# A change to a kernel

A Trainium2 kernel in raw Bass. Each change is traced through the code before it is run; then its result is given, and at the end why.

## The inputs

From the reference program:

~~~python
kernel_name = 'mk_audio_tower_d1_tok_audfeat1024_r4_69e794'
~~~

The reference program's inputs, by name, type and shape:

~~~text
x: float32 [32, 750, 256]
L0_tok_h0: float32 [8]
L0_attn_Wk: float32 [256, 256]
L0_attn_Wr: float32 [256, 256]
L0_attn_Wo: float32 [256, 256]
L0_attn_time_decay: float32 [256]
L0_attn_time_first: float32 [256]
L0_ffn_router_w: float32 [256, 8]
L0_ffn_router_b: float32 [8]
L0_ffn_W1: float32 [8, 256, 1024]
L0_ffn_b1: float32 [8, 1024]
L0_ffn_W2: float32 [8, 1024, 256]
L0_ffn_b2: float32 [8, 256]
~~~

## The kernel

This version passes the check below. Parts that the changes do not touch are left out, as marked.

~~~python
from contextlib import ExitStack
import concourse.bass as bass
from concourse import mybir
ALU = mybir.AluOpType
ACT = mybir.ActivationFunctionType
F32 = mybir.dt.float32
F32R = mybir.dt.float32r
BF16 = mybir.dt.bfloat16
I32 = mybir.dt.int32
U32 = mybir.dt.uint32
AX = mybir.AxisListType
P = 128
B, T_IN, C = 32, 750, 256
TAPS = 8
T_MID = (T_IN + TAPS - 1) // 2
T = (T_MID + TAPS - 1) // 2
LEFT = TAPS - 2
NTOK = B * T
PAIRS = B // 2
HC = C // P
SEQ = 2 * HC
TP = T + 1
REST = T - P
K_FIRST = (4 * (P - 1) + 4) // P
K_REST = -(-(T_IN - (4 * P - 3 * LEFT)) // P)
STARTS = [P * n for n in range(K_FIRST)] + [T_IN - P * (K_REST - n) for n in range(K_REST)]
NKI = len(STARTS)
assert K_FIRST * P > 4 * (P - 1) + 3 and STARTS[K_FIRST] <= 4 * P - 3 * LEFT
HALVES = [[s for s in range(K_FIRST) if P * s <= 4 * (o + REST - 1) + 3 and P * (s + 1) > 4 * o - 3 * LEFT] for o in (0, REST)]
HALF_N = max(len(b) for b in HALVES)
assert P == 2 * REST
KM, NKM = 126, 3
PAIR_TOK = 2 * T
E, FF = 8, 1024
FC = FF // P
TS, TH = 512, 256
R, RH = TS // P, TH // P
NB = 2 * NTOK // TS
NS = 7
MAXT = NTOK // TS
REG = NTOK + TS
NT = NB + NS
NC = NT + 1
ROW = C + 3
LIST = E * REG + TS
NOGRP, NOGRP_H = E * REG // R, E * REG // RH
WROW = 2 * FF + FC * C + FC
W2AT, B1AT = 2 * FF, 2 * FF + FC * C
NEG = -1e38
EPS = 1e-5
EMAX = 2.0 ** 54
CAP = 2.0 ** 55
BEFORE = -30.0
BAND1, BAND2 = 2 * P + 2 * KM + LEFT, 4 * KM + 2 * T
TAP0 = P + 2 * (KM - 1)
TAPR = LEFT + KM - 1 + 2 * KM
ROW1, ROW2 = BAND1 + 2 * (KM - 1), BAND2 + KM - 1
class Pair:
    def __init__(self, g, s):
        self.g, self.s = g, s
    def at(self, per_pair, more=0):
        return self.g * (2 * per_pair) + (per_pair * self.s + more)
    def first(self):
        return isinstance(self.g, int) and self.g == 0 and self.s == 0
    def last(self):
        return isinstance(self.g, int) and 2 * self.g + self.s == PAIRS - 1
    def slot_at(self, per_use, more=0):
        return self.g * per_use + more
STEPS = 5
class Tables:
    def __init__(self, nc, ctx):
        def sb(name, shape, dt=F32):
            return ctx.enter_context(nc.sbuf_tensor(name, shape, dt))
# ... lines 74 to 80 left out
    def pairs(i):
        return [Pair((i - lag) // 2, (i - lag) % 2) if 0 <= i - lag < PAIRS else None for lag in range(STEPS)]
# ... lines 83 to 90 left out
def tokens_to_experts(nc, x, taps, taps_down, wkT, wrT, woT, decay, first, rw, rb, out, rows, lists, tables):
    ctx = ExitStack()
    def sb(name, shape, dt=F32):
        return ctx.enter_context(nc.sbuf_tensor(name, shape, dt))
    def ps(name, n=1):
        return ctx.enter_context(nc.psum_tensor(name, [P, 512 * n], F32))
    def sem(name):
        return ctx.enter_context(nc.semaphore(name))
    with ctx:
        wk, wr, wo = sb("wk", [P, HC, C]), sb("wr", [P, HC, C]), sb("wo", [P, HC, C])
        rws, rbs = sb("rws", [P, HC, E]), sb("rbs", [P, E])
        dec, u = sb("dec", [P, HC]), sb("u", [P, HC])
        w, nw = sb("w", [P, HC]), sb("nw", [P, HC])
        wseq = sb("wseq", [P, SEQ, TP])
        diag = sb("diag", [P, P], I32)
        band1, band2 = sb("band1", [P, BAND1]), sb("band2", [P, BAND2])
        ident = tables.ident
        before, ones = sb("before", [P, P], BF16), sb("ones", [P, P], BF16)
        filt = sb("filt", [P, K_FIRST, P])
        filt_rest = sb("filt_rest", [P, K_REST, REST])
        eid_i, eid = sb("eid_i", [P, E], I32), sb("eid", [P, E])
        reg_i = sb("reg_i", [P, E], I32)
        ends = sb("region_ends", [P, E])
        tok_i, tok = sb("tok_i", [P, 4], I32), sb("tok", [P, 3])
        c_eps = sb("c_eps", [P, 1])
        c_one, c_before = sb("c_one", [P, SEQ, 1]), sb("c_before", [P, SEQ, 1])
        zrow, nobody = sb("zrow", [P, R * C]), sb("nobody", [P, LIST // P], U32)
        xin = sb("xin", [P, 2, 2, NKI, C])
        h = sb("h", [P, 3 * PAIRS, C])
        st1, st2 = sb("st1", [P, 3, 6]), sb("st2", [P, 3, 6])
        mv1, mv2 = sb("mv1", [P, 3, 2]), sb("mv2", [P, 3, 2])
        lv1, rs1, nb1 = (sb(n, [P, 3]) for n in ("lv1", "rs1", "nb1"))
        lv2, rs2, nb2 = (sb(n, [P, 3]) for n in ("lv2", "rs2", "nb2"))
        xn = sb("xn", [P, 3, C])
        xnT = sb("xnT", [P, HC, PAIR_TOK])
        kpad = sb("kpad", [P, 2, SEQ, TP])
        v, er = sb("v", [P, 2, SEQ, TP]), sb("er", [P, SEQ, T])
        pp = sb("pp", [P, SEQ, TP])
        dl = sb("dl", [P, SEQ, T])
        dist = sb("dist", [P, 2, SEQ, T])
        es, e2sv = sb("es", [P, 2, SEQ, TP]), sb("e2sv", [P, SEQ, TP])
        e1s, e2s = es[:, 0], es[:, 1]
        ey = sb("ey", [P, SEQ, T])
        sa, sb_ = sb("sa", [P, SEQ, TP]), sb("sbb", [P, SEQ, TP])
        t2, num = sb("t2", [P, SEQ, T]), sb("num", [P, SEQ * T])
        div = sb("div", [P, 2, SEQ * T])
        lnd, inv = sb("lnd", [P, 2, SEQ * T]), sb("inv", [P, 2, SEQ * T])
        oT = sb("oT", [P, HC, 3 * P])
        h1 = sb("h1", [P, 2, 3, C])
        xs = sb("xs", [P, 2, 3, ROW])
        x2T = sb("x2T", [P, HC, 3 * P])
        lg, eq, cand, oh1, lg2, cand2, oh2, place, pl1 = (
            sb(n, [P, 3, E]) for n in ("lg", "eq", "cand", "oh1", "lg2", "cand2", "oh2", "place", "pl1"))
        sel = sb("sel", [P, 3, E], BF16)
        m1, m2, i1, i2, dm, ed, ed1 = (sb(n, [P, 3]) for n in ("m1", "m2", "i1", "i2", "dm", "ed", "ed1"))
        slots, tid = sb("slots", [P, 2, 6], U32), sb("tid", [P, 2, 3], U32)
        jcol_i, jcol, lim_i, part_i, part = tables.jcol_i, tables.jcol, tables.lim_i, tables.part_i, tables.part
        ej, table, e_no = tables.ej, tables.table, eid
        cnt, onesE, full, rem, large, some, little = (
            sb(n, [P, E]) for n in ("cnt", "onesE", "full", "rem", "large", "some", "little"))
        c_large, c_little, g_large, g_little, given = (
            sb(n, [P, E]) for n in ("c_large", "c_little", "g_large", "g_little", "given"))
        n_big, n_half, halves, end_big, end_half = (
            sb(n, [P, E]) for n in ("n_big", "n_half", "halves", "end_big", "end_half"))
        left, left2, sum_full = sb("left", [P, 1]), sb("left2", [P, 1]), sb("sum_full", [P, 1])
        grp_big, grp_half = sb("grp_big", [P, E]), sb("grp_half", [P, E])
        more = sb("more", [P, E, MAXT])
        past, oh, pick = (sb(n, [P, NC, E]) for n in ("past", "oh", "pick"))
        ecl, grp, live, idx_f = (sb(n, [P, NC]) for n in ("ecl", "grp", "live", "idx_f"))
        conv_ps, wo_ps, kr_ps = ps("conv_ps", 2), ps("wo_ps", 2), [ps("kr_ps0"), ps("kr_ps1")]
        tp_ps, cnt_ps = ps("tp_ps"), ps("cnt_ps")
        x2_ps = tp_ps[:, 0:3 * P], wo_ps[:, 512:512 + 3 * P]
        lg_ps = cnt_ps[:, 0:24].rearrange("p (t e) -> p t e", e=E)
        rank_ps, tot_ps = cnt_ps[:, 32:56], cnt_ps[:, 64:72]
        params, loaded, tok_next = sem("params"), sem("loaded"), sem("tok_next")
        stats_seen, slots_seen, sp_seen, act_seen = sem("stats_seen"), sem("slots_seen"), sem("sp_seen"), sem("act_seen")
        tab = sem("tab")
        iotas, consts, bands, filt_done, ready = sem("iotas"), sem("consts"), sem("bands"), sem("filt_done"), sem("ready")
        setup_act, pads = sem("setup_act"), sem("pads")
        seeded = sem("seeded")
        x_loaded = [sem("x_loaded0"), sem("x_loaded1")]
        h1_stored = [sem("h1_stored0"), sem("h1_stored1")]
        rows_stored = [sem("rows_stored0"), sem("rows_stored1")]
        listed = [sem("listed0"), sem("listed1")]
        zeroed = sem("zeroed")
        conv_done, h_taken = sem("conv_done"), sem("h_taken")
        ln1, ln2 = sem("ln1"), sem("ln2")
        rstd1, rstd2 = sem("rstd1"), sem("rstd2")
        xn_ready, t1_done, t1_taken = sem("xn_ready"), sem("t1_done"), sem("t1_taken")
        kr_done, kr_taken, er_ready = sem("kr_done"), sem("kr_taken"), sem("er_ready")
        diffs, clamped, exps, state = sem("diffs"), sem("clamped"), sem("exps"), sem("state")
        inv_ready, o_ready, wo_done = sem("inv_ready"), sem("o_ready"), sem("wo_done")
        xn2_ready, t2T_done, t2T_taken = sem("xn2_ready"), sem("t2T_done"), sem("t2T_taken")
        lg_done, route, gate_exp, rank_done = sem("lg_done"), sem("route"), sem("gate_exp"), sem("rank_done")
        N_LN1, N_LN2, N_DIFF, N_EXP, N_STATE, N_OUT, N_ROUTE = 7, 8, 2, 3, 7, 3, 25
        def tile_of_h(q, t):
            return h[:, bass.ds(q.at(3, t), 1), :].rearrange("p a c -> p (a c)")
        block = ctx.enter_context(nc.Block())
        @block.sync
        def _(sp):
            for dst, src, step in ((band1, taps, 2), (band2, taps_down, 1)):
                sp.dma_start(dst[0:KM, :], bass.AP(src.tensor, src.offset, [[step, KM], [1, dst.shape[1]]])).then_inc(bands, 16)
            sp.dma_start(dec[:, :], decay).then_inc(params, 16)
            sp.dma_start(u[:, :], first).then_inc(params, 16)
            def end_of_waits():
                sp.sem_inc(sp_seen, 1)
            def load(q):
                if not isinstance(q.g, int) or q.g:
                    sp.wait_ge(conv_done, q.at(1, -1))
                    end_of_waits()
                for b in range(2):
                    for lo, n in ((0, K_FIRST), (K_FIRST, K_REST)):
                        src = x[bass.ds(q.at(2, b), 1), STARTS[lo]:STARTS[lo] + n * P, :].rearrange("a (s p) c -> (a p) s c", p=P)
                        sp.dma_start(xin[:, q.s, b, lo:lo + n], src).then_inc(x_loaded[q.s], 16)
            load(Pair(0, 0))
            for dst, src in ((wk, wkT), (wr, wrT), (wo, woT), (rws, rw)):
                sp.dma_start(dst[:, :, :], src.rearrange("(k p) n -> p k n", p=P)).then_inc(loaded, 16)
            sp.dma_start(rbs[:, :], rb.rearrange("(a k) -> a k", a=1).partition_broadcast(P)).then_inc(loaded, 16)
            load(Pair(0, 1))
            sp.wait_ge(pads, 2)
            sp.dma_start(lists.rearrange("(p n) a -> p (n a)", p=P), nobody[:, :]).then_inc(zeroed, 16)
            sp.dma_start(rows[NTOK:NTOK + 1, :], zrow[0:1, 0:ROW]).then_inc(zeroed, 16)
            sp.dma_start(out[NTOK:NTOK + TS, :].rearrange("(p r) c -> p (r c)", p=P),
                         zrow[:, :]).then_inc(zeroed, 16)
            def put(q, dst, src, done):
                seq = dst[bass.ds(q.at(PAIR_TOK), PAIR_TOK), :].rearrange("(b t) c -> b t c", b=2)
                sp.dma_start(seq[:, 0:P, :].rearrange("b t c -> t b c"), src[:, q.s, 0:2, :]).then_inc(done[q.s], 16)
                for b in range(2):
                    sp.dma_start(seq[b, P:T, :], src[b * REST:(b + 1) * REST, q.s, 2, :]).then_inc(done[q.s], 16)
            def body(p0, p1, p2, p3, p4):
                if p3:
                    sp.wait_ge(ln2, p3.at(N_LN2, 1))
                    end_of_waits()
                    put(p3, out, h1, h1_stored)
                if p4:
                    sp.wait_ge(route, p4.at(N_ROUTE, 22))
                    end_of_waits()
                    put(p4, rows, xs, rows_stored)
                if p0 and not (isinstance(p0.g, int) and p0.g == PAIRS // 2 - 1):
                    load(Pair(p0.g + 1, p0.s))
            rounds(sp, body, PAIRS - 2)
            sp.wait_ge(zeroed, 48)
            for s in range(2):
                sp.wait_ge(h1_stored[s], 48 * (PAIRS // 2))
                sp.wait_ge(rows_stored[s], 48 * (PAIRS // 2))
                sp.wait_ge(listed[s], 96 * (PAIRS // 2))
        @block.gpsimd
        def _(pool):
            pool.iota(diag[:, :], [[1, P]], base=0, channel_multiplier=-1).then_inc(iotas, 1)
            pool.iota(eid_i[:, :], [[1, E]], base=0, channel_multiplier=0).then_inc(iotas, 1)
            pool.iota(reg_i[:, :], [[REG, E]], base=0, channel_multiplier=0).then_inc(iotas, 1)
            pool.iota(tok_i[:, 0:2], [[T, 2]], base=0, channel_multiplier=1).then_inc(iotas, 1)
            pool.iota(tok_i[:, 2:4], [[P - REST, 2]], base=P, channel_multiplier=1).then_inc(iotas, 1)
            pool.iota(jcol_i[:, 0:NB], [[1, NB]], base=0, channel_multiplier=0).then_inc(iotas, 1)
            pool.iota(jcol_i[:, NB:NC], [[1, NC - NB]], base=0, channel_multiplier=0).then_inc(iotas, 1)
            pool.iota(lim_i[:, :], [[TS, MAXT]], base=TS, channel_multiplier=0).then_inc(iotas, 1)
            pool.iota(part_i[:, 0:R], [[1, R]], base=0, channel_multiplier=R).then_inc(iotas, 1)
            pool.iota(part_i[:, R:R + 1], [[0, 1]], base=0, channel_multiplier=1).then_inc(iotas, 1)
            pool.memset(zrow[:, :], 0.0).then_inc(pads, 1)
            pool.memset(nobody[:, :], NTOK).then_inc(pads, 1)
            pool.memset(c_eps[:, :], EPS).then_inc(pads, 1)
            pool.memset(es[:, 0, :, 0:1], 0.0).then_inc(pads, 1)
            pool.memset(es[:, 1, :, 0:1], 1.0).then_inc(pads, 1)
            pool.memset(c_one[:, :, :], 1.0).then_inc(pads, 1)
            pool.memset(c_before[:, :, :], BEFORE).then_inc(pads, 1)
            pool.wait_ge(pads, 7)
            def body(p0, p1, p2, p3, p4):
                if p1:
                    pool.wait_ge(kr_taken, p1.at(4, 2))
                    pool.tensor_tensor(kpad[:, p1.s, :, 0:1], kpad[:, p1.s, :, 1:2], c_before[:, :, :], ALU.add).then_inc(seeded, 1)
                    pool.wait_ge(kr_taken, p1.at(4, 4))
                    pool.tensor_tensor(v[:, p1.s, :, 0:1], v[:, p1.s, :, 1:2], c_one[:, :, :], ALU.mult).then_inc(seeded, 1)
                if p4:
                    pool.wait_ge(route, p4.at(N_ROUTE, N_ROUTE))
                    pool.sem_inc(slots_seen, 1)
                    for c in range(6):
                        pool.indirect_dma_start(lists, bass.IndirectOffsetOnAxis(slots[:, p4.s, c:c + 1], 0),
                                                tid[:, p4.s, c % 3:c % 3 + 1], None).then_inc(listed[p4.s], 16)
            pool.wait_ge(zeroed, 48)
            rounds(pool, body)
        @block.scalar
        def _(act):
            act.preload_act_table_set("natural_log_exp_and_others")
            act.wait_ge(params, 32)
            act.activation(nw[:, :], dec[:, :], ACT.Exp).then_inc(setup_act, 1)
            act.wait_ge(consts, 10)
            def body(p0, p1, p2, p3, p4):
                def kr(j):
                    k = j % 2
                    dst = (kpad[:, p1.s, 2 * k:2 * k + 2, 1:TP], v[:, p1.s, 2 * k:2 * k + 2, 1:TP])[j // 2]
                    act.wait_ge(kr_done, p1.at(4, j + 1))
                    act.activation(dst, kr_ps[k][:, 0:PAIR_TOK].rearrange("p (b t) -> p b t", b=2), ACT.Copy).then_inc(kr_taken, 1)
                def root(q, stats, n, at, var, lv, rs, done):
                    act.wait_ge(stats, q.at(n, at))
                    act.activation(lv[:, :], var, ACT.Ln, bias=c_eps[:, 0:1]).then_inc(done, 1)
                    act.wait_ge(done, q.at(2, 1))
                    act.activation(rs[:, :], lv[:, :], ACT.Exp, scale=-0.5).then_inc(done, 1)
                if p1:
                    act.wait_ge(ln1, p1.at(N_LN1, N_LN1))
                    act.wait_ge(t1_done, p1.at(HC))
                    act.sem_inc(act_seen, 1)
                    for t in range(3):
                        act.activation(xn[:, t, :], tile_of_h(p1, t), ACT.Identity,
                                       bias=nb1[:, t:t + 1], scale=rs1[:, t:t + 1]).then_inc(xn_ready, 1)
                if p2:
                    act.wait_ge(state, p2.at(N_STATE))
                    act.wait_ge(diffs, p2.at(N_DIFF, 2))
                    for k in range(HC):
                        a = slice(2 * k, 2 * k + 2)
                        act.activation(ey[:, a, :], dl[:, a, :], ACT.Exp, bias=u[:, k:k + 1]).then_inc(exps, 1)
                    for n, (sign, bias) in enumerate(((1.0, nw), (-1.0, w))):
                        for k in range(HC):
                            a = slice(2 * k, 2 * k + 2)
                            act.activation(dist[:, n, a, :], dl[:, a, :], ACT.Relu, bias=bias[:, k:k + 1], scale=sign).then_inc(clamped, 1)
                if p0:
                    act.wait_ge(conv_done, p0.at(1, 1))
                    act.sem_inc(act_seen, 1)
                    act.activation(h[:, bass.ds(p0.at(3), 3), :], conv_ps[:, 0:3 * C].rearrange("p (t c) -> p t c", c=C),
                                   ACT.Copy).then_inc(h_taken, 1)
                if p1:
                    act.wait_ge(kr_done, p1.at(4))
                    for k in range(HC):
                        act.wait_ge(t1_done, p1.at(HC, k + 1))
                        act.activation(xnT[:, k, :], kr_ps[k][:, 0:PAIR_TOK], ACT.Copy).then_inc(t1_taken, 1)
                if p2:
                    act.wait_ge(clamped, p2.at(4, 4))
                    act.activation(es[:, :, :, 1:TP], dist[:, :, :, :], ACT.Exp, scale=-1.0).then_inc(exps, 1)
                    act.activation(er[:, :, :], v[:, p2.s, :, 1:TP], ACT.Exp, scale=-1.0).then_inc(er_ready, 1)
                if p4:
                    act.wait_ge(route, p4.at(N_ROUTE, 14))
                    act.activation(ed[:, :], dm[:, :], ACT.Exp).then_inc(gate_exp, 1)
                if p1:
                    kr(0)
                    kr(1)
                if p0:
                    root(p0, ln1, N_LN1, 6, mv1[:, :, 1], lv1, rs1, rstd1)
                if p3:
                    root(p3, ln2, N_LN2, 7, mv2[:, :, 1], lv2, rs2, rstd2)
                if p1:
                    kr(2)
                if p3:
                    act.wait_ge(ln2, p3.at(N_LN2, N_LN2))
                    act.wait_ge(rows_stored[p3.s], p3.slot_at(48))
                    for t in range(3):
                        act.activation(xs[:, p3.s, t, 0:C], h1[:, p3.s, t, :], ACT.Identity,
                                       bias=nb2[:, t:t + 1], scale=rs2[:, t:t + 1]).then_inc(xn2_ready, 1)
                if p1:
                    kr(3)
                if p3:
                    act.wait_ge(lg_done, p3.at(1))
                    for k in range(HC):
                        act.wait_ge(t2T_done, p3.at(HC, k + 1))
                        act.activation(x2T[:, k, :], x2_ps[k], ACT.Copy).then_inc(t2T_taken, 1)
                if p2:
                    act.wait_ge(state, p2.at(N_STATE, 5))
                    act.activation(lnd[:, :, :], div[:, :, :], ACT.Ln).then_inc(inv_ready, 1)
                    act.wait_ge(inv_ready, p2.at(2, 1))
                    act.wait_ge(o_ready, p2.at(N_OUT))
                    act.activation(inv[:, :, :], lnd[:, :, :], ACT.Exp, scale=-1.0).then_inc(inv_ready, 1)
            rounds(act, body)
        @block.tensor
        def _(pe):
            pe.wait_ge(bands, 32)
            mats = []
            for s, start in enumerate(STARTS):
                o, n = (0, P) if s < K_FIRST else (P, REST)
                dst = conv_ps[:, s * P:(s + 1) * P] if s < K_FIRST else conv_ps[:, 512 + (s - K_FIRST) * REST:512 + (s - K_FIRST + 1) * REST]
                for q in range(NKM):
                    a = P + start - 2 * KM * q + LEFT
                    if 0 < a < BAND1 - P:
                        b = 2 * KM + 2 * o - KM * q
                        mats.append((dst, band1[0:KM, a:a + P], band2[0:KM, b:b + 2 * n:2], s))
            for i, (dst, lhs, rhs, s) in enumerate(mats):
                last = pe.matmul(dst, lhs, rhs, start=i == 0 or mats[i - 1][3] != s, stop=i == len(mats) - 1 or mats[i + 1][3] != s)
            last.then_inc(filt_done, 1)
            pe.wait_ge(ready, 2)
            pe.wait_ge(consts, 4)
            def transposes(src, dst, done, k, by_sequence):
                for t in range(3):
                    o = dst[:, t * P:(t + 1) * P]
                    if by_sequence:
                        o = dst[:, t * T:t * T + P] if t < 2 else dst[:, 0:PAIR_TOK].rearrange("p (b t) -> p b t", b=2)[:, :, P:T]
                    last = pe.transpose(o, src[:, t, k * P:(k + 1) * P], ident[:, :])
                last.then_inc(done, 1)
            def conv_first(q):
                pe.wait_ge(x_loaded[q.s], q.slot_at(64, 64))
                pe.wait_ge(h_taken, q.at(1))
                for b in range(2):
                    for n in range(HALF_N):
                        for half, blocks in enumerate(HALVES):
                            if n < len(blocks):
                                rows_ = slice(half * REST, (half + 1) * REST)
                                pe.matmul(conv_ps[rows_, b * C:(b + 1) * C], filt[:, blocks[n], rows_], xin[:, q.s, b, blocks[n], :],
                                          start=n == 0, stop=n == len(blocks) - 1)
            def conv_rest(q):
                for s in range(K_REST):
                    for b in range(2):
                        last = pe.matmul(conv_ps[b * REST:(b + 1) * REST, 2 * C:3 * C], filt_rest[:, s, :], xin[:, q.s, b, K_FIRST + s, :],
                                         start=s == 0, stop=s == K_REST - 1)
                last.then_inc(conv_done, 1)
            def project(q):
                pe.wait_ge(o_ready, q.at(N_OUT, 3))
                pe.wait_ge(ln2, q.at(N_LN2))
                for t in range(3):
                    for k in range(HC):
                        last = pe.matmul(wo_ps[:, t * C:(t + 1) * C], oT[:, k, t * P:(t + 1) * P], wo[:, k, :], start=k == 0, stop=k == HC - 1)
                last.then_inc(wo_done, 1)
            def kr(q, j):
                pe.wait_ge(kr_taken, q.at(4, max(0, j - 1)))
                m = j % 2
                for k in range(HC):
                    last = pe.matmul(kr_ps[m][:, 0:PAIR_TOK], (wk, wr)[j // 2][:, k, m * P:(m + 1) * P], xnT[:, k, :],
                                     start=k == 0, stop=k == HC - 1)
                last.then_inc(kr_done, 1)
            def body(p0, p1, p2, p3, p4):
                if p0:
                    conv_first(p0)
                    conv_rest(p0)
                if p1:
                    if p1.first():
                        pe.wait_ge(loaded, 16 * 5)
                    pe.wait_ge(xn_ready, p1.at(3, 3))
                    pe.wait_ge(kr_taken, p1.at(4))
                    for k in range(HC):
                        transposes(xn, kr_ps[k], t1_done, k, True)
                if p3:
                    project(p3)
                if p4:
                    ranks(p4)
                if p1:
                    pe.wait_ge(t1_taken, p1.at(HC, HC))
                    for j in range(4):
                        kr(p1, j)
                if p3:
                    pe.wait_ge(xn2_ready, p3.at(3, 3))
                    pe.wait_ge(ln2, p3.at(N_LN2, 1))
                    pe.wait_ge(t2T_taken, p3.at(HC))
                    for k in range(HC):
                        transposes(xs[:, p3.s], x2_ps[k], t2T_done, k, False)
                if p3:
                    pe.wait_ge(t2T_taken, p3.at(HC, HC))
                    if not p3.first():
                        pe.wait_ge(route, p3.at(N_ROUTE, 19 - N_ROUTE))
                    for t in range(3):
                        for k in range(HC):
                            last = pe.matmul(cnt_ps[:, t * E:(t + 1) * E], x2T[:, k, t * P:(t + 1) * P], rws[:, k, :],
                                             start=k == 0, stop=k == HC - 1)
                    last.then_inc(lg_done, 1)
            def ranks(q):
                pe.wait_ge(route, q.at(N_ROUTE, 13))
                flat = sel[:, :, :].rearrange("p t e -> p (t e)")
                pe.matmul(rank_ps[:, 2 * E:3 * E], ones[:, :], flat[:, 0:E], start=True, stop=False, skip_group_check=True)
                pe.matmul(rank_ps[:, E:3 * E], ones[:, :], flat[:, 0:2 * E], start=False, stop=False, skip_group_check=True)
                pe.matmul(rank_ps, before[:, :], flat, start=False, stop=True, skip_group_check=True)
                for t in range(3):
                    last = pe.matmul(tot_ps, ones[:, :], sel[:, t, :], start=t == 0, stop=t == 2)
                last.then_inc(rank_done, 1)
            rounds(pe, body)
        @block.vector
        def _(dve):
# ... lines 451 to 466 left out
            rest = conv_ps[:, 512:512 + K_REST * REST].rearrange("p (s t) -> p s t", t=REST)
            dve.tensor_copy(filt_rest[:, :, :], rest).then_inc(ready, 1)
            dve.wait_ge(consts, 10)
            for k in range(HC):
                dve.tensor_scalar(wseq[:, 2 * k:2 * k + 2, :], wseq[:, 2 * k:2 * k + 2, :], w[:, k:k + 1], None, ALU.add).then_inc(consts, 1)
            dve.wait_ge(consts, 12)
            dve.memset(wseq[:, :, 0:1], -3e38).then_inc(consts, 1)
            dve.wait_ge(consts, 13)
            dve.wait_ge(pads, 7)
            dve.wait_ge(loaded, 16 * 5)
            def statistics(q, src, st, mv, done, n, at, step):
                dve.wait_ge(done, q.at(n, at))
                dve.sem_inc(stats_seen, 1)
                for t in range(3):
                    dve.bn_stats(st[:, t, :], src(t)).then_inc(done, 1)
                    step()
                for t in range(3):
                    dve.wait_ge(done, q.at(n, at + t + 1))
                    dve.sem_inc(stats_seen, 1)
                    dve.bn_aggr(mv[:, t, :], st[:, t, :]).then_inc(done, 1)
                    step()
            def shift(q, mv, rs, nb, roots, used, done):
                dve.wait_ge(roots, q.at(2, 2))
                dve.wait_ge(used, q.at(3))
                dve.scalar_tensor_tensor(out=nb[:, :], in0=mv[:, :, 0], scalar=-1.0, in1=rs[:, :], op0=ALU.mult, op1=ALU.mult).then_inc(done, 1)
            def flat(a):
                return a[:, :, :].rearrange("p a t -> p (a t)")
            def body(p0, p1, p2, p3, p4):
                def route_to(k):
                    if p4:
                        while routed[0] < k:
                            router[routed[0]](p4)
                            routed[0] += 1
                def route_on():
                    route_to(routed[0] + 1)
                routed = [0]
                if p2:
                    dve.wait_ge(kr_taken, p2.at(4, 2))
                    dve.wait_ge(seeded, p2.at(2, 1))
                    dve.wait_ge(diffs, p2.at(N_DIFF))
                    dve.tensor_tensor_scan(flat(pp), flat(wseq), kpad[:, p2.s].rearrange("p a t -> p (a t)"), NEG,
                                           ALU.add, ALU.max).then_inc(diffs, 1)
                    dve.wait_ge(clamped, p2.at(4))
                    dve.wait_ge(exps, p2.at(N_EXP))
                    dve.wait_ge(diffs, p2.at(N_DIFF, 1))
                    dve.tensor_tensor(dl[:, :, :], kpad[:, p2.s, :, 1:TP], pp[:, :, 0:T], ALU.subtract).then_inc(diffs, 1)
                route_to(2)
                if p3:
                    dve.wait_ge(inv_ready, p3.at(2, 2))
                    dve.wait_ge(wo_done, p3.at(1))
                    dve.tensor_tensor(num[:, :], num[:, :], inv[:, 0, :], ALU.mult).then_inc(o_ready, 1)
                    route_to(3)
                    dve.wait_ge(o_ready, p3.at(N_OUT, 1))
                    for n, (a, o) in enumerate(((slice(0, P), oT[:, :, 0:2 * P]), (slice(P, T), oT[:, :, 2 * P:3 * P]))):
                        dve.tensor_tensor(o.rearrange("p k (b t) -> p k b t", b=2), *(
                            i.rearrange("p (k b t) -> p k b t", k=HC, b=2)[:, :, :, a] for i in (num[:, :], inv[:, 1, :])),
                            ALU.mult).then_inc(o_ready, 1)
                        route_to(4 + n)
                if p2:
                    dve.wait_ge(exps, p2.at(N_EXP, 2))
                    dve.wait_ge(kr_taken, p2.at(4, 4))
                    dve.wait_ge(state, p2.at(N_STATE))
                    dve.scalar_tensor_tensor(out=t2[:, :, :], in0=ey[:, :, :], scalar=CAP, in1=v[:, p2.s, :, 1:TP],
                                             op0=ALU.min, op1=ALU.mult).then_inc(state, 1)
                if p0:
                    dve.wait_ge(h_taken, p0.at(1, 1))
                    statistics(p0, lambda t: tile_of_h(p0, t), st1, mv1, ln1, N_LN1, 0, lambda: route_to(min(14, routed[0] + 2)))
                route_to(14)
                if p3:
                    dve.wait_ge(wo_done, p3.at(1, 1))
                    dve.wait_ge(h1_stored[p3.s], p3.slot_at(48))
                    dve.tensor_tensor(h1[:, p3.s], wo_ps[:, 0:3 * C].rearrange("p (t c) -> p t c", c=C),
                                      h[:, bass.ds(p3.at(3), 3), :], ALU.add).then_inc(ln2, 1)
                    route_to(15)
                    statistics(p3, lambda t: h1[:, p3.s, t, :], st2, mv2, ln2, N_LN2, 1, lambda: route_to(16))
                if p2:
                    dve.wait_ge(exps, p2.at(N_EXP, 3))
                    dve.wait_ge(seeded, p2.at(2, 2))
                    dve.tensor_tensor(flat(e2sv), e2s.rearrange("p a t -> p (a t)"), v[:, p2.s].rearrange("p a t -> p (a t)"),
                                      ALU.mult).then_inc(state, 1)
                if p3:
                    shift(p3, mv2, rs2, nb2, rstd2, xn2_ready, ln2)
                if p0:
                    shift(p0, mv1, rs1, nb1, rstd1, xn_ready, ln1)
                route_to(19)
                if p2:
                    dve.tensor_tensor_scan(flat(sb_), e1s.rearrange("p a t -> p (a t)"), e2s.rearrange("p a t -> p (a t)"), 0.0,
                                           ALU.mult, ALU.add).then_inc(state, 1)
                    route_to(20)
                    dve.wait_ge(inv_ready, p2.at(2))
                    dve.wait_ge(state, p2.at(N_STATE, 3))
                    dve.scalar_tensor_tensor(out=div[:, 0, :].rearrange("p (a t) -> p a t", t=T), in0=ey[:, :, :], scalar=CAP,
                                             in1=sb_[:, :, 0:T], op0=ALU.min, op1=ALU.add).then_inc(state, 1)
                    route_to(22)
                    dve.wait_ge(er_ready, p2.at(1, 1))
                    dve.tensor_scalar(div[:, 1, :], er[:, :, :].rearrange("p a t -> p (a t)"), EMAX, 1.0, ALU.min, ALU.add).then_inc(state, 1)
                if p2:
                    dve.wait_ge(state, p2.at(N_STATE, 2))
                    dve.tensor_tensor_scan(flat(sa), e1s.rearrange("p a t -> p (a t)"), flat(e2sv), 0.0, ALU.mult, ALU.add).then_inc(state, 1)
                route_to(N_ROUTE)
                if p2:
                    dve.wait_ge(state, p2.at(N_STATE, 6))
                    dve.wait_ge(o_ready, p2.at(N_OUT))
                    dve.tensor_tensor(num[:, :].rearrange("p (a t) -> p a t", t=T), t2[:, :, :], sa[:, :, 0:T], ALU.add).then_inc(state, 1)
            def over_e(a):
                return a.unsqueeze(2).to_broadcast([P, 3, E])
            def over_t(a):
                return a.unsqueeze(1).to_broadcast([P, 3, E])
            def route_step(ins):
                ins.then_inc(route, 1)
            def after(q, k):
                dve.wait_ge(route, q.at(N_ROUTE, k))
            def logits(q):
                dve.wait_ge(lg_done, q.at(1, 1))
                after(q, 0)
                route_step(dve.tensor_tensor(lg[:, :, :], lg_ps, over_t(rbs[:, :]), ALU.add))
            def best(q):
                after(q, 1)
                route_step(dve.tensor_reduce(m1[:, :], lg[:, :, :], AX.X, ALU.max))
            def is_best(q):
                after(q, 2)
                route_step(dve.tensor_tensor(eq[:, :, :], lg[:, :, :], over_e(m1[:, :]), ALU.is_equal))
            def best_numbers(q):
                after(q, 3)
                route_step(dve.scalar_tensor_tensor(out=cand[:, :, :], in0=eq[:, :, :], scalar=-float(E), in1=over_t(eid[:, :]),
                                                    op0=ALU.mult, op1=ALU.add))
            def first_number(q):
                after(q, 4)
                route_step(dve.tensor_reduce(i1[:, :], cand[:, :, :], AX.X, ALU.min))
            def is_first(q):
                after(q, 5)
                route_step(dve.tensor_tensor(oh1[:, :, :], cand[:, :, :], over_e(i1[:, :]), ALU.is_equal))
            def other_logits(q):
                after(q, 6)
                route_step(dve.scalar_tensor_tensor(out=lg2[:, :, :], in0=oh1[:, :, :], scalar=-3e38, in1=lg[:, :, :],
                                                    op0=ALU.mult, op1=ALU.add))
            def second(q):
                after(q, 7)
                route_step(dve.tensor_reduce(m2[:, :], lg2[:, :, :], AX.X, ALU.max))
            def is_second_best(q):
                after(q, 8)
                route_step(dve.tensor_tensor(eq[:, :, :], lg2[:, :, :], over_e(m2[:, :]), ALU.is_equal))
            def second_numbers(q):
                after(q, 9)
                route_step(dve.scalar_tensor_tensor(out=cand2[:, :, :], in0=eq[:, :, :], scalar=-float(E), in1=over_t(eid[:, :]),
                                                    op0=ALU.mult, op1=ALU.add))
            def second_number(q):
                after(q, 10)
                route_step(dve.tensor_reduce(i2[:, :], cand2[:, :, :], AX.X, ALU.min))
            def is_second(q):
                after(q, 11)
                route_step(dve.tensor_tensor(oh2[:, :, :], cand2[:, :, :], over_e(i2[:, :]), ALU.is_equal))
            def selected(q):
                after(q, 12)
                route_step(dve.tensor_tensor(sel[:, :, :], oh1[:, :, :], oh2[:, :, :], ALU.add))
            def difference(q):
                route_step(dve.tensor_tensor(dm[:, :], m2[:, :], m1[:, :], ALU.subtract))
            def first_expert(q):
                dve.wait_ge(rows_stored[q.s], q.slot_at(48))
                route_step(dve.tensor_scalar(xs[:, q.s, :, C + 2], i1[:, :], float(E), None, ALU.add))
            def numbers(q):
                dve.wait_ge(tok_next, q.at(1))
                dve.wait_ge(listed[q.s], q.slot_at(96))
                route_step(dve.tensor_copy(tid[:, q.s, :], tok[:, :]))
            def gate_sum(q):
                dve.wait_ge(gate_exp, q.at(1, 1))
                route_step(dve.tensor_scalar(ed1[:, :], ed[:, :], 1.0, None, ALU.add))
            def places(q):
                dve.wait_ge(rank_done, q.at(1, 1))
                route_step(dve.tensor_tensor(place[:, :, :], rank_ps.rearrange("p (t e) -> p t e", e=E), over_t(ends[:, :]), ALU.add))
            def first_gate(q):
                after(q, 17)
                route_step(dve.reciprocal(xs[:, q.s, :, C], ed1[:, :]))
            def first_places(q):
                after(q, 18)
                route_step(dve.tensor_tensor(pl1[:, :, :], place[:, :, :], oh1[:, :, :], ALU.mult))
            def second_gate(q):
                after(q, 20)
                route_step(dve.tensor_tensor(xs[:, q.s, :, C + 1], ed[:, :], xs[:, q.s, :, C], ALU.mult))
            def second_places(q):
                route_step(dve.tensor_tensor(lg2[:, :, :], place[:, :, :], oh2[:, :, :], ALU.mult))
            def first_place(q):
                after(q, 21)
                with nc.allow_low_precision("whole numbers"):
                    route_step(dve.tensor_reduce(slots[:, q.s, 0:3], pl1[:, :, :], AX.X, ALU.add))
            def second_place(q):
                after(q, 23)
                with nc.allow_low_precision("whole numbers"):
                    route_step(dve.tensor_reduce(slots[:, q.s, 3:6], lg2[:, :, :], AX.X, ALU.add))
            def new_ends(q):
                after(q, 18)
                route_step(dve.tensor_tensor(ends[:, :], tot_ps, ends[:, :], ALU.add))
                dve.tensor_scalar(tok[:, :], tok[:, :], float(PAIR_TOK), None, ALU.add).then_inc(tok_next, 1)
            router = [logits, best, is_best, best_numbers, first_number, is_first, other_logits, second, is_second_best,
                      second_numbers, second_number, is_second, selected, difference, first_expert, numbers, gate_sum,
                      places, new_ends, first_gate, first_places, second_gate, second_places, first_place, second_place]
            assert len(router) == N_ROUTE
            rounds(dve, body)
            dve.wait_ge(route, N_ROUTE * PAIRS)
            def over_tiles(a, n=NC):
                return a.unsqueeze(1).to_broadcast([P, n, E])
            def over_experts(a, n=NC):
                return a.unsqueeze(2).to_broadcast([P, n, E])
            steps = [0]
            def step(ins, wait=True):
                steps[0] += 1
                ins.then_inc(tab, 1)
                if wait:
                    dve.wait_ge(tab, steps[0])
# ... lines 676 to 728 left out
    def __init__(self, q, i):
        self.q, self.i, self.s = q, i, i % 2
        self.r = RH if i == 3 else R
        self.col = q * 1 + NB if i == 3 else q * 3 + i
    def first(self):
        return isinstance(self.q, int) and self.q == 0 and self.i == 0
    def nxt(self):
        return Tile(self.q, self.i + 1) if self.i < 3 else Tile(self.q + 1, 0)
    def prev(self):
        return Tile(self.q, self.i - 1) if self.i else Tile(self.q - 1, 3)
    def after(self):
        return self.nxt().nxt()
    def exists(self):
        return not isinstance(self.q, int) or 0 <= 4 * self.q + self.i < NT
    def at(self, per, more=0):
        return self.q * (4 * per) + (self.i * per + more)
    def rows(self, more=0):
        return self.q * (3 * R + RH) + (self.i * R + more)
    def in_slot(self, per, more=0):
        return self.q * (2 * per) + ((self.i // 2) * per + more)
    def rows_in_slot(self, more=0):
        per_q = 2 * R if self.s == 0 else R + RH
        return self.q * (16 * per_q) + 16 * ((self.i // 2) * R + more)
# ... lines 752 to 760 left out
def experts(nc, ew, b2, out, rows, lists, tables):
    ctx = ExitStack()
    def sb(name, shape, dt=F32):
        return ctx.enter_context(nc.sbuf_tensor(name, shape, dt))
    def ps(name):
        return ctx.enter_context(nc.psum_tensor(name, [P, 512], F32))
    def sem(name):
        return ctx.enter_context(nc.semaphore(name))
    with ctx:
# ... lines 770 to 783 left out
        xt = [ps("xt0"), ps("xt1")]
        idx_ready, waits_over = sem("idx_ready"), sem("waits_over")
        w_in, tid_in, x_in, b2_in, y_sent = ([sem(f"{n}{s}") for s in range(2)] for n in ("w_in", "tid_in", "x_in", "b2_in", "y_sent"))
        xt_done, xhi_done, xlo_done = sem("xt_done"), sem("xhi_done"), sem("xlo_done")
        whi_done, wlo_done, b1_done = sem("whi_done"), sem("wlo_done"), sem("b1_done")
        hp_done, hid_done, hhi_done, hlo_done = sem("hp_done"), sem("hid_done"), sem("hhi_done"), sem("hlo_done")
        acc_done, y_taken, y_ready, marks = sem("acc_done"), sem("y_taken"), sem("y_ready"), sem("marks")
        N_MARK = 6
        PIECE = B1AT // FC
        ej, part, table, ident = tables.ej, tables.part, tables.table, tables.ident
        T0, LAST = Tile(0, 0), Tile((NT - 1) // 4, (NT - 1) % 4)
        def acc_of(j, r):
            return acc[j.s][r // 2][:, (r % 2) * C:(r % 2 + 1) * C]
# ... lines 797 to 800 left out
            def end_of_waits():
                pool.sem_inc(waits_over, 1)
            def gather_w(j):
                pool.indirect_dma_start(raw[:, j.s, :], None, ew, bass.IndirectOffsetOnAxis(idx[:, j.i, 0:1], 0)).then_inc(w_in[j.s], 16)
            def gather_tid(j):
                pool.indirect_dma_start(tid[:, j.s, 0:j.r], None, groups[j.r],
                                        bass.IndirectOffsetOnAxis(idx[:, j.i, 1:2], 0)).then_inc(tid_in[j.s], 16)
            def gather_x(j):
                pool.wait_ge(tid_in[j.s], j.in_slot(16, 16))
                end_of_waits()
                for r in range(j.r):
                    pool.indirect_dma_start(xg[:, j.s, r, :], None, rows,
                                            bass.IndirectOffsetOnAxis(tid[:, j.s, r:r + 1], 0)).then_inc(x_in[j.s], 16)
            def gather_b2(j):
                pool.indirect_dma_start(b2s[:, j.s, :], None, b2, bass.IndirectOffsetOnAxis(idx[:, j.i, 2:3], 0)).then_inc(b2_in[j.s], 16)
# ... lines 816 to 825 left out
            def body(j):
                a, n, p = j.after(), j.nxt(), j.prev()
                if a.exists():
                    pool.wait_ge(idx_ready, a.at(1, 1))
                    pool.wait_ge(wlo_done, j.at(FC, FC))
                    pool.wait_ge(b1_done, j.at(1, 1))
                    pool.wait_ge(marks, j.at(N_MARK, N_MARK))
                    pool.wait_ge(x_in[j.s], j.rows_in_slot(j.r))
                    end_of_waits()
                    gather_w(a)
                    gather_tid(a)
                if p.exists():
                    pool.wait_ge(y_taken, j.rows())
                    end_of_waits()
                if n.exists():
                    gather_b2(n)
                if p.exists():
                    send(p)
                if a.exists():
                    pool.wait_ge(xt_done, j.at(HC, HC))
                    gather_x(a)
# ... lines 847 to 859 left out
            def x_high(j, k):
                act.wait_ge(xt_done, j.at(HC, k + 1))
                act.activation(xhi[:, j.s, k, 0:j.r * P], xt[k][:, 0:j.r * P], ACT.Copy).then_inc(xhi_done, 1)
            def w_high(j, k):
                act.activation(whi[:, j.s, k * PIECE:(k + 1) * PIECE], raw[:, j.s, k * PIECE:(k + 1) * PIECE], ACT.Copy).then_inc(whi_done, 1)
            def first():
                act.wait_ge(w_in[0], 16)
                for k in range(FC):
                    w_high(T0, k)
                    if k in (3, 4):
                        x_high(T0, k - 3)
            def gated(j):
                act.wait_ge(marks, j.at(N_MARK, N_MARK))
                act.wait_ge(y_sent[j.s], j.rows_in_slot())
                for r in range(j.r):
                    act.wait_ge(y_taken, j.rows(r + 1))
                    act.activation(yout[:, j.s, r, :], ysum[:, j.s, r, :], ACT.Copy, scale=gate[:, j.i, r:r + 1]).then_inc(y_ready, 1)
            def body(j):
                n, p = j.nxt(), j.prev()
                for c in range(FC):
                    act.wait_ge(hp_done, j.at(FC, c + 1))
                    if c == 0:
                        act.wait_ge(b1_done, j.at(1, 1))
                    if p.exists() or c >= 2:
                        act.wait_ge(hlo_done, j.at(FC, c - 1))
                    act.activation(hid[:, c % 2, 0:j.r * P], hp[c % 2][:, 0:j.r * P], ACT.Relu, bias=b1[:, j.s, c:c + 1]).then_inc(hid_done, 1)
                    if n.exists():
                        if c == 0:
                            act.wait_ge(w_in[n.s], n.in_slot(16, 16))
                        if c == FC // 2 and p.exists():
                            act.wait_ge(acc_done, j.at(1))
                        w_high(n, c)
                    if c == 3 and p.exists():
                        gated(p)
                    if c in (4, 5) and n.exists():
                        x_high(n, c - 4)
# ... lines 896 to 899 left out
            def transposes(j):
                pe.wait_ge(x_in[j.s], j.rows_in_slot(j.r))
                pe.wait_ge(xlo_done, j.at(HC))
                for k in range(HC):
                    for r in range(j.r):
                        last = pe.transpose(xt[k][:, r * P:(r + 1) * P], xg[:, j.s, r, k * P:(k + 1) * P], ident[:, :])
                    last.then_inc(xt_done, 1)
# ... lines 907 to 931 left out
            def body(j):
                for c in range(FC):
                    up(j, c)
                    if c >= 2:
                        down(j, c - 2)
                    elif j.prev().exists():
                        down(j.prev(), c + FC - 2)
                    if c == 3 and j.nxt().exists():
                        transposes(j.nxt())
# ... lines 941 to 945 left out
            def indices(j):
                dve.tensor_copy(idx[:, j.i, :].unsqueeze(1), table[:, bass.ds(j.col, 1), :]).then_inc(idx_ready, 1)
            def w_low(j, k):
                a = slice(k * PIECE, (k + 1) * PIECE)
                dve.wait_ge(whi_done, j.at(FC, k + 1))
                dve.tensor_tensor(wlo[:, j.s, a], raw[:, j.s, a], whi[:, j.s, a].bitcast(F32), ALU.subtract).then_inc(wlo_done, 1)
            def x_low(j, k):
                dve.wait_ge(xhi_done, j.at(HC, k + 1))
                dve.tensor_tensor(xlo[:, j.s, k, 0:j.r * P], xt[k][:, 0:j.r * P], xhi[:, j.s, k, 0:j.r * P].bitcast(F32), ALU.subtract).then_inc(xlo_done, 1)
            def bias(j):
                dve.tensor_copy(b1[:, j.s, :], raw[:, j.s, B1AT:WROW]).then_inc(b1_done, 1)
            def mark(j):
                def after(k):
                    dve.wait_ge(marks, j.at(N_MARK, k))
# ... lines 960 to 978 left out
            def sums(j):
                dve.wait_ge(acc_done, j.at(1, 1))
                dve.wait_ge(b2_in[j.s], j.in_slot(16, 16))
                if not j.first() and not j.prev().first():
                    dve.wait_ge(y_ready, j.prev().rows())
                for r in range(j.r):
                    dve.tensor_tensor(ysum[:, j.s, r, :], acc_of(j, r), b2s[:, j.s, :], ALU.add).then_inc(y_taken, 1)
# ... lines 986 to 995 left out
            def body(j):
                a, n, p = j.after(), j.nxt(), j.prev()
                for c in range(FC):
                    dve.wait_ge(hid_done, j.at(FC, c + 1))
                    dve.tensor_copy(hhi[:, c % 4, 0:j.r * P], hid[:, c % 2, 0:j.r * P]).then_inc(hhi_done, 1)
                    dve.wait_ge(hhi_done, j.at(FC, c + 1))
                    dve.tensor_tensor(hlo[:, c % 4, 0:j.r * P], hid[:, c % 2, 0:j.r * P], hhi[:, c % 4, 0:j.r * P].bitcast(F32), ALU.subtract).then_inc(hlo_done, 1)
                    if n.exists():
                        if c == 0:
                            dve.wait_ge(w_in[n.s], n.in_slot(16, 16))
                            if p.exists():
                                dve.wait_ge(hid_done, j.at(FC))
                            bias(n)
                        w_low(n, c)
                    if c == 1 and a.exists():
                        if p.exists():
                            dve.wait_ge(w_in[j.s], j.in_slot(16))
                            dve.wait_ge(tid_in[j.s], j.in_slot(16))
                            dve.wait_ge(b2_in[j.s], j.in_slot(16))
                        indices(a)
                    if c == 2 and p.exists():
                        sums(p)
                    if c in (5, 6) and n.exists():
                        x_low(n, c - 5)
                    if c == 7 and n.exists():
                        if not isinstance(j.q, int) or 4 * j.q + j.i >= 3:
                            dve.wait_ge(y_ready, p.prev().rows())
                            dve.wait_ge(y_sent[n.s], p.rows_in_slot())
                        mark(n)
            tiles(dve, first, body)
            sums(LAST)
def audio_tower(nc, x, taps, taps_down, wkT, wrT, woT, decay, first, rw, rb, ew, b2, out):
    rows = nc.dram_tensor("token_rows", (NTOK + 1, ROW), F32, kind="Internal").ap()
    lists = nc.dram_tensor("expert_lists", (LIST, 1), U32, kind="Internal").ap()
    with ExitStack() as ctx:
        tables = Tables(nc, ctx)
        tokens_to_experts(nc, x, taps, taps_down, wkT, wrT, woT, decay, first, rw, rb, out, rows, lists, tables)
        experts(nc, ew, b2, out, rows, lists, tables)
def kernel(x, L0_tok_h0, L0_attn_Wk, L0_attn_Wr, L0_attn_Wo, L0_attn_time_decay, L0_attn_time_first,
# ... lines 1035 to 1038 left out
    def arr(a):
        return np.asarray(a)
# ... lines 1041 to 1054 left out
    for name, a in ins.items():
        arrays[f"in_{name}"] = np.ascontiguousarray(a)
        args[name] = nc.dram_tensor(f"in_{name}", a.shape, mybir.dt.from_np(a.dtype), kind="ExternalInput").ap()
    out = nc.dram_tensor("out_rows", (NTOK + TS, C), F32, kind="ExternalOutput").ap()
# ... lines 1059 to 1062 left out
~~~

## The check

Each version is built for the chip and then run in the instruction-level simulator with its race detector on. The run must end, and the outputs must be finite and agree with the reference within bounds. A version can fail by a data race, a semaphore race, a deadlock, NaN or inf, wrong values, a read of memory that it has not written, or a refusal by the build. The simulator fills memory that was never written with NaN and refuses most reads of bytes that still belong to an earlier tile.

## Change 1, to the kernel above

~~~diff
--- before.py
+++ after.py
@@ -167,7 +167,7 @@
         tab = sem("tab")
         iotas, consts, bands, filt_done, ready = sem("iotas"), sem("consts"), sem("bands"), sem("filt_done"), sem("ready")
         setup_act, pads = sem("setup_act"), sem("pads")
-        seeded = sem("seeded")
+        seeded, product = sem("seeded"), sem("product")
         x_loaded = [sem("x_loaded0"), sem("x_loaded1")]
         h1_stored = [sem("h1_stored0"), sem("h1_stored1")]
         rows_stored = [sem("rows_stored0"), sem("rows_stored1")]
@@ -182,7 +182,7 @@
         inv_ready, o_ready, wo_done = sem("inv_ready"), sem("o_ready"), sem("wo_done")
         xn2_ready, t2T_done, t2T_taken = sem("xn2_ready"), sem("t2T_done"), sem("t2T_taken")
         lg_done, route, gate_exp, rank_done = sem("lg_done"), sem("route"), sem("gate_exp"), sem("rank_done")
-        N_LN1, N_LN2, N_DIFF, N_EXP, N_STATE, N_OUT, N_ROUTE = 7, 8, 2, 3, 7, 3, 25
+        N_LN1, N_LN2, N_DIFF, N_EXP, N_STATE, N_OUT, N_ROUTE = 7, 8, 2, 3, 6, 3, 25
         def tile_of_h(q, t):
             return h[:, bass.ds(q.at(3, t), 1), :].rearrange("p a c -> p (a c)")
         block = ctx.enter_context(nc.Block())
@@ -255,6 +255,11 @@
             pool.memset(c_before[:, :, :], BEFORE).then_inc(pads, 1)
             pool.wait_ge(pads, 7)
             def body(p0, p1, p2, p3, p4):
+                if p2:
+                    pool.wait_ge(seeded, p2.at(2, 2))
+                    pool.wait_ge(exps, p2.at(N_EXP, 3))
+                    pool.wait_ge(state, p2.at(N_STATE))
+                    pool.tensor_tensor(e2sv[:, :, :], es[:, 1], v[:, p2.s], ALU.mult).then_inc(product, 1)
                 if p1:
                     pool.wait_ge(kr_taken, p1.at(4, 2))
                     pool.tensor_tensor(kpad[:, p1.s, :, 0:1], kpad[:, p1.s, :, 1:2], c_before[:, :, :], ALU.add).then_inc(seeded, 1)
@@ -342,7 +347,7 @@
                         act.wait_ge(t2T_done, p3.at(HC, k + 1))
                         act.activation(x2T[:, k, :], x2_ps[k], ACT.Copy).then_inc(t2T_taken, 1)
                 if p2:
-                    act.wait_ge(state, p2.at(N_STATE, 5))
+                    act.wait_ge(state, p2.at(N_STATE, 4))
                     act.activation(lnd[:, :, :], div[:, :, :], ACT.Ln).then_inc(inv_ready, 1)
                     act.wait_ge(inv_ready, p2.at(2, 1))
                     act.wait_ge(o_ready, p2.at(N_OUT))
@@ -541,9 +546,6 @@
                     statistics(p3, lambda t: h1[:, p3.s, t, :], st2, mv2, ln2, N_LN2, 1, lambda: route_to(16))
                 if p2:
                     dve.wait_ge(exps, p2.at(N_EXP, 3))
-                    dve.wait_ge(seeded, p2.at(2, 2))
-                    dve.tensor_tensor(flat(e2sv), e2s.rearrange("p a t -> p (a t)"), v[:, p2.s].rearrange("p a t -> p (a t)"),
-                                      ALU.mult).then_inc(state, 1)
                 if p3:
                     shift(p3, mv2, rs2, nb2, rstd2, xn2_ready, ln2)
                 if p0:
@@ -554,18 +556,18 @@
                                            ALU.mult, ALU.add).then_inc(state, 1)
                     route_to(20)
                     dve.wait_ge(inv_ready, p2.at(2))
-                    dve.wait_ge(state, p2.at(N_STATE, 3))
+                    dve.wait_ge(state, p2.at(N_STATE, 2))
                     dve.scalar_tensor_tensor(out=div[:, 0, :].rearrange("p (a t) -> p a t", t=T), in0=ey[:, :, :], scalar=CAP,
                                              in1=sb_[:, :, 0:T], op0=ALU.min, op1=ALU.add).then_inc(state, 1)
                     route_to(22)
                     dve.wait_ge(er_ready, p2.at(1, 1))
                     dve.tensor_scalar(div[:, 1, :], er[:, :, :].rearrange("p a t -> p (a t)"), EMAX, 1.0, ALU.min, ALU.add).then_inc(state, 1)
                 if p2:
-                    dve.wait_ge(state, p2.at(N_STATE, 2))
+                    dve.wait_ge(product, p2.at(1, 1))
                     dve.tensor_tensor_scan(flat(sa), e1s.rearrange("p a t -> p (a t)"), flat(e2sv), 0.0, ALU.mult, ALU.add).then_inc(state, 1)
                 route_to(N_ROUTE)
                 if p2:
-                    dve.wait_ge(state, p2.at(N_STATE, 6))
+                    dve.wait_ge(state, p2.at(N_STATE, 5))
                     dve.wait_ge(o_ready, p2.at(N_OUT))
                     dve.tensor_tensor(num[:, :].rearrange("p (a t) -> p a t", t=T), t2[:, :, :], sa[:, :, 0:T], ALU.add).then_inc(state, 1)
             def over_e(a):
~~~

### Trace

1. The diff, hunk by hunk.
 a. A new semaphore `product`.
 b. `N_STATE` goes from 7 to 6, which touches every `at(N_STATE...)` wait.
 c. Pool's body gains, at its head, a `p2` block: three waits, then a multiply of `es[:, 1]` by `v[:, p2.s]` into `e2sv`, incrementing `product`.
 d. ACT's wait before `lnd` goes from offset 5 to 4.
 e. DVE loses the multiply into `e2sv`, its `state` increment and the wait `seeded, p2.at(2, 2)`.
 f. DVE's wait before `div[:, 0, :]` goes from 3 to 2. The wait before the `sa` scan changes from `state` 2 to `product, p2.at(1, 1)`. The wait before the last add goes from 6 to 5.

2. Shapes and operand legality. `T_MID = (750+7)//2 = 378`, `T = 385//2 = 192`, `TP = 193`, `SEQ = 4`. `e2sv[:, :, :]`, `es[:, 1]` and `v[:, p2.s]` are each [128, 4, 193] F32 in SBUF. Pool already runs `tensor_tensor` with `ALU.mult` on slices of `v`. No PSUM operand appears, so Pool's lack of a PSUM port does not matter. No SBUF is added. `p2.s` is a Python integer, so no dynamic address enters.

3. Recounting `state` per pair q. In DVE's order the increments are now: `t2` 1, `sb_` 2, `div[:, 0]` 3, `div[:, 1]` 4, `sa` 5, `num` 6. That is six, equal to `N_STATE`. `div[:, 0]` reads `sb_` and waits 6q+2. ACT's `lnd` reads both halves of `div` and waits 6q+4. The `num` add reads `t2` and `sa` and waits 6q+5. For pair 0 these are 2, 4, 5; for pair 15 they are 92, 94, 95, with a final total of 96. Only DVE increments `state` in printed lines, and each later wait names the producer it needs.

4. Does Pool read its inputs only after they are written? Take pair 0, whose `p2` round is round 2. `es[:, :, :, 1:TP]` is written by ACT's exponential, which is the third `exps` increment; Pool waits `exps >= 3`. Column 0 of `es` comes from Pool memsets, covered by `pool.wait_ge(pads, 7)`. `v` column 0 is Pool's second `seeded` step; Pool waits `seeded >= 2`. The remaining columns of `v` come from ACT's `kr(2)` and `kr(3)`, and the seeding instruction itself followed `kr_taken, p1.at(4, 4)`, so they are covered too. For pair 7 the values are `exps >= 24`, `seeded >= 16`, `state >= 42`.
 The Trainium skill's GPSIMD reference warns that consecutive Pool instructions are not a barrier between the Q7 cores; here an explicit semaphore wait stands between seeding and multiply, and the partitions match as well.

5. Is `e2sv` overwritten while the previous `sa` scan still reads it? Pool waits `state, p2.at(N_STATE)`, for pair 1 `state >= 6`. The sixth increment belongs to `num`, which waited for `sa`'s fifth. So the old scan has completed before the new write. In the other direction, DVE waits `product >= q+1` right before the scan, and only Pool's multiply increments `product`, once per pair. Write after write on `e2sv` is separated by the same `state` wait.

6. The new reader is on Pool: can ACT overwrite `v` or `es` under it? `v[:, s]` for pair q is next written by ACT for pair q+2, in round q+3. There ACT's body first reaches `act.wait_ge(state, p2.at(N_STATE))` with `p2` = q+1, i.e. `state >= 6(q+1)`, ahead of `kr(2)`. Reaching that value needs `sa` of pair q, which followed `product >= q+1`, hence Pool's completed read. The same chain guards the new exponential into `es`. If `p1` = q+2 exists, then `p2` = q+1 exists, so the guard is never skipped. Pool's own seeding of `v` column 0 in round q+3 comes behind `kr_taken` increments that are behind this guard.

7. Which order was lost with the removed DVE block? Its waits were `exps` (kept) and `seeded, p2.at(2, 2)` (gone). The `sb_` scan that now follows reads only `e1s` and `e2s`, covered by `exps`. `t2` reads `v` columns 1 onward and waits `kr_taken, p2.at(4, 4)`. DVE still waits `seeded, p2.at(2, 1)` for `kpad`. Could that odd value be met by the wrong increment? Pool waits `seeded >= 2q` at the head of round q+1, before issuing pair q's first seeding, so both earlier increments have landed. After that first one, the second follows another wait on `kr_taken`. Its source order on the Pool queue is unchanged.
 One detail: `kr_taken, p1.at(4, 4)` does not itself wait for the `kpad` add, but both increments come from the same cores working through their shares in queue order, and each join is over all eight cores; the second cannot finish on any core before the first.

8. Is there a cycle, since Pool's product now stands before seeding? In round i Pool needs the third `exps` of `p2`. ACT gets there after `state` and `ln1` values from round i-1, `diffs` of round i, `conv_done` of `p0`, `t1_done` of `p1`, and `clamped`. DVE's `diffs` need `seeded` from Pool's round i-1. PE's convolution and transposes need `x_loaded`, `h_taken`, `xn_ready` and old `kr_taken`. None needs Pool's round i.
 Then DVE's `sa` needs `product`. Pool's seeding needs ACT's `kr(0)` to `kr(3)`; `kr(2)` and `kr(3)` follow the `root` steps, and `kr(3)` also an `ln2` wait, and what these need of DVE it issues before `sa`. ACT's `lnd` needs `state` 4, issued before `sa`. `route_to(N_ROUTE)` follows `sa`, and Pool's `p4` block waits for route 25 only after the product was issued. The chain has no back edge.
 The `listed` wait in `numbers` uses `slot_at(96)`, the earlier pair in the same slot, two rounds back.

9. First and last rounds. In round 2, `p2` = pair 0 and `state >= 0` passes at once. In round 17, `p2` = pair 15, `p1` and `p0` are absent, and Pool waits `exps >= 48`, `seeded >= 32`, `state >= 90`; all are reached. DVE's last product wait is 16, equal to the count. The body of `rounds` is left out, but it already drives `p1` and `p4` through the same call on Pool.

10. Numerics. Each element is the same F32 product; column 0 is still 1.0 times the seed and the scan is unchanged. DVE and Pool sharing a port pair costs time only.

11. Weighing. No fault was found. The riskiest new access is Pool's read of `v` and `es`, which ACT later overwrites without waiting on `product`; it closes through `dve.wait_ge(product, p2.at(1, 1))` before the `sa` scan and ACT's `act.wait_ge(state, p2.at(N_STATE))`. The forecast is a pass, with the small residue in left-out lines.

Verdict before the run: it passes the check (chance of passing: 90 in 100).

### Result

The version passed the check. It also gave the right result on a Trainium2 chip.

## Why change 1 passed

A near version failed with a data race:

~~~text
RaceCondition: Single-core race (core 0)
READ(v) without proper synchronization with prior op WRITE(v) which is Pool instruction #24, but this READ is only synchronized with Pool instructions through #23.
Prior Instruction I-375 :  PL TensorTensor wait:S[kr_taken]>=4 out=[dt.float32@v_set:[[1544, 128], [193, 4]]] in=[dt.float32@v_set+1:[[1544, 128], [193, 4]], dt.float32@c_one_set:[[4, 128], [1, 4]]] op=AluOpType.mult  update:S[seeded]++1
Current Instruction I-378 :  PL TensorTensor wait:S[state]>=0 out=[dt.float32@e2sv_set:[[772, 128], [1, 772]]] in=[dt.float32@es_set+772:[[1544, 128], [1, 772]], dt.float32@v_set:[[1544, 128], [1, 772]]] op=AluOpType.mult  update:S[product]++1
~~~

From that version to this one:

~~~diff
--- before.py
+++ after.py
@@ -257,4 +257,5 @@
             def body(p0, p1, p2, p3, p4):
                 if p2:
+                    pool.wait_ge(seeded, p2.at(2, 2))
                     pool.wait_ge(exps, p2.at(N_EXP, 3))
                     pool.wait_ge(state, p2.at(N_STATE))
~~~

The place most easily broken is the new multiply on Pool, which reads `v[:, p2.s]` including column 0. That column is written by Pool itself: `pool.tensor_tensor(v[:, p1.s, :, 0:1], ...).then_inc(seeded, 1)`, issued one round earlier. Being on the same queue does not order the two accesses; the line that does is `pool.wait_ge(seeded, p2.at(2, 2))`, which the change carries over from the removed DVE block.

The near version lacks exactly that line. Its message names the pair: I-375, the seeding write of `v` that updates `seeded`, and I-378, the multiply into `e2sv` waiting on `state` at 0. The reader is synchronized only through Pool instruction #23, and the write is #24. That the producer must be awaited even on one engine comes from the message; the Trainium skill's GPSIMD reference demands such a wait on the chip where a different core wrote the partitions.

The other directions also hold. DVE's scan into `sa` waits `product, p2.at(1, 1)`, the next multiply waits `state, p2.at(N_STATE)`, and ACT's overwrites of `v` and `es` come behind `state` of the pair before. With one increment gone, `state` has six per pair, matching `N_STATE` and the waits 2, 4 and 5.

The trace in hindsight. The forecast was right. Step 4 decided it: "Pool waits `seeded >= 2`", and for pair 7 `seeded >= 16`, the very wait the near version lacks. Steps 3, 5 and 6 recount correctly.
Step 7's words that the second seeding "cannot finish on any core before the first" hold only core by core: one core may finish its share of the second while another still works on the first. Its conclusion about DVE's odd wait, 2q+1, stands: each core takes its shares in queue order and the second increment needs all eight cores, so it cannot come before the first instruction is done. Pool's own wait needs no such argument, since 2q+2 is the total of both increments and neither alone meets it.
Step 9 guessed at the unprinted `rounds`; the pass settles that the simulated run ends, and the chip run gave the right result.

To carry over. When an elementwise step moves to Pool, carry over its wait on every producer's semaphore, including one whose producer is an earlier Pool instruction on the same queue.
